# A change to a kernel

A Trainium2 kernel in raw Bass. Each change is traced through the code before it is run; then its result is given, and at the end why.

## The inputs

From the reference program:

~~~python
kernel_name = 'mk_macaron_d1_jaxref_r8_d34b66'
~~~

The reference program's inputs, by name, type and shape:

~~~text
L0_attn_hidden_states: float32 [1, 2048, 512]
L0_attn_Wq: float32 [4096, 512]
L0_attn_Wk: float32 [1024, 512]
L0_attn_Wv: float32 [1024, 512]
L0_attn_Wo: float32 [512, 4096]
L0_attn_Wg: float32 [4096, 512]
L0_attn_Win: float32 [32, 512]
L0_attn_dt_bias: float32 [32]
L0_attn_A_log_bias: float32 [32]
L0_attn_gnorm_w: float32 [128]
L0_ffn_router_weight: float32 [64, 512]
L0_ffn_router_bias: float32 [64]
L0_ffn_expert_bias: float32 [64, 512]
~~~

## The kernel

This version passes the check below. Parts that the changes do not touch are left out, as marked.

~~~python
from contextlib import ExitStack
import numpy as np
import concourse.bass as bass
from concourse import mybir
F32 = mybir.dt.float32
BF16 = mybir.dt.bfloat16
ALU = mybir.AluOpType
ACT = mybir.ActivationFunctionType
AX = mybir.AxisListType
P = 128
HID = 512
KT = HID // P
H, KVH = 32, 8
G = H // KVH
L = 2048
NCH = L // P
BLK = 4
TB = BLK * P
NB = L // TB
NE = 64
TOPK = 8
EPS = 1e-5
FAR = 1.0e30
GW = G * P
NPIECE = 2 + 3 * G
PK, PQ, PV_, PG, PO = 0, 1, 1 + G, 2 + G, 2 + 2 * G
NFILL = 2 + 2 * G
PEEL = 3
FILLS = {0: {"A": 0, "B": 1, "C": 2}, 1: {"A": 3, "B": 4, "C": 5}, 2: {"A": 6, "B": 7}, 3: {"A": 8, "B": 9}}
FILL_BANK = (0, 1, 2, 1, 0, 1, 2, 0, 2, 1)
OUT_BANK = (0, 2, 1, 2)
OUT_BANK_END = {10: 1, 11: 2, 12: 0, 13: 1, 14: 0, 15: 1}
AFTER_FILL = {0: 3, 1: 2, 3: 2, 5: 2, 7: 3, 8: 2}
AFTER_FILL_PEELED = {0: 3, 1: 3, 2: 3, 3: 2, 4: 4, 5: 2, 6: 4, 7: 3}
HI = {9: (0, 1), 10: (2, 3), 11: (4, 5), 12: (6, 7), 13: (8, 9), 17: (10, 11), 18: (12, 13)}
LO_POOL = {n: HI[n][:1] for n in HI}
LO_DVE = {n: HI[n][1:] for n in HI}
LOADS = {3: (0, 1), 9: (2, 3), 10: (4, 5), 11: (6, 7), 12: (8, 9), 13: (10, 11), 17: (12, 13)}
POOL_LO = [i for n in sorted(LO_POOL) for i in LO_POOL[n]]
DVE_LO = [i for n in sorted(LO_DVE) for i in LO_DVE[n]]
def steps(last):
    return range(PEEL, NCH if last else NCH + PEEL)
def weights_at(when, n, last):
    return () if last else when.get(n if n >= PEEL else n + NCH, ())
def filled(n, last):
    return {} if last and n // BLK == NB - 1 else FILLS[n % BLK]
def use_of(b, item):
    return NFILL * b + item
def z_turn(n, last=False):
# ... lines 50 to 55 left out
def out_bank(n, last):
    return OUT_BANK_END[n] if last and n in OUT_BANK_END else OUT_BANK[(n + 2) % BLK]
def cs_event(n):
    return n - (n + 1) // NCH
def in_event(n):
    return n - n // NCH - 1
def build(nc, x, cos, sin, masks, wall, rwt, rb, eb2, wint, dtb, alog, gn, out):
    rows_dram = nc.dram_tensor("rows_dram", (NCH, KVH, GW), F32).ap()
    with ExitStack() as ctx:
        def sb(name, shape, dt=F32):
            return ctx.enter_context(nc.sbuf_tensor(name, shape, dt))
        class Sem:
            def __init__(self, name, per=0, before=0, free=0):
                self.sem = ctx.enter_context(nc.semaphore(name))
                self.per, self.base, self.free = per, before + free, free
            def at(self, g, idx):
                assert self.base + idx >= 0 or (isinstance(g, int) and g * self.per + self.base + idx >= 0), "waits are above zero"
                return g * self.per + (self.base + idx + 1)
        ACC = sb("ACC", [P, NCH, HID])
        XTH = sb("XTH", [P, KT, L], BF16)
        XTL = sb("XTL", [P, KT, L], BF16)
        COS = sb("COS", [P, L])
        SIN = sb("SIN", [P, L])
        WH = sb("WH", [P, NPIECE, HID], BF16)
        WL = sb("WL", [P, NPIECE, HID], BF16)
        STAGE = sb("STAGE", [P, 2, HID])
        EG = sb("EG", [P, NCH * H])
        WJ = sb("WJ", [P, NCH * H])
        DT = sb("DT", [P, NCH * H])
        DCH = sb("DCH", [P, NCH * H])
        NG = sb("NG", [P, NCH * H])
        ROWS = sb("ROWS", [P, 2, GW])
        AFTER = sb("AFTER", [P, P])
        IDF = sb("IDF", [P, P])
        IDB = sb("IDB", [P, P], BF16)
        HALF = sb("HALF", [P, G])
        EPSC = sb("EPSC", [P, G])
        GNH = sb("GNH", [P, 1])
        RWT = sb("RWT", [P, KT, NE])
        RB = sb("RB", [P, NE])
        EBH = sb("EBH", [P, HID], BF16)
        EBL = sb("EBL", [P, HID], BF16)
        BS = sb("BS", [P, 2, BLK, 6])
        MV = sb("MV", [P, 2, BLK, 2])
        VE = sb("VE", [P, 2, BLK])
        RSTD = sb("RSTD", [P, 2, BLK])
        NMR = sb("NMR", [P, 2, BLK])
        BANK = [ctx.enter_context(nc.psum_tensor(f"B{i}", [P, 512], F32)) for i in range(8)]
        RING = (BANK[0], BANK[1], BANK[3])
        B_S, B_PV, B_IN, B_CS, B_T = BANK[2], *BANK[4:8]
        LOGITS, TURNED, MIX, DOTS = BANK[0], BANK[1], BANK[2:6], BANK[6]
        def memory(stack, tensors):
            return [stack.enter_context(nc.sbuf_tensor(name, shape, dt)) for name, shape, dt in tensors]
        with ExitStack() as over:
            MASKS, ONES, DTB, ALOG, SPD, GF, NGT = memory(over, (
                ("MASKS", [P, 3, P], F32), ("ONES", [P, P], F32), ("DTB", [P, H], F32), ("ALOG", [P, H], F32),
                ("SPD", [P, 2, 7, BLK * H], F32), ("GF", [P, NCH * H], F32), ("NGT", [P, NB, P], F32)))
        PF = sb("PF", [P, GW])
        PH = sb("PH", [P, 2, GW], BF16)
        PL = sb("PL", [P, 2, GW], BF16)
        WVF = sb("WVF", [P, G, P])
        WVH = sb("WVH", [P, GW], BF16)
        WVL = sb("WVL", [P, GW], BF16)
        YF = sb("YF", [P, GW])
        SS = sb("SS", [P, G])
        RM = sb("RM", [P, G])
        RR = sb("RR", [P, G])
        ZTH = sb("ZTH", [P, 2, GW], BF16)
        ZTL = sb("ZTL", [P, 2, GW], BF16)
        ST = sb("ST", [P, GW])
        STH = sb("STH", [P, GW], BF16)
        STL = sb("STL", [P, GW], BF16)
        with ExitStack() as over:
            (XN, XNT, LG, MX, MR, NM, EX, SUM, MK, WU, S8, RC, HRC, WS, WN, WHL, WT, WINF, WINH, WINL,
             EBF, GN) = memory(over, (
                ("XN", [P, 2, BLK, HID], F32), ("XNT", [P, BLK, HID], F32),
                ("LG", [P, BLK, NE], F32), ("MX", [P, BLK, TOPK], F32), ("MR", [P, BLK, NE], F32), ("NM", [P, BLK], F32),
                ("EX", [P, BLK, NE], F32), ("SUM", [P, BLK], F32), ("MK", [P, BLK, NE], F32), ("WU", [P, BLK, NE], F32),
                ("S8", [P, BLK], F32), ("RC", [P, BLK], F32), ("HRC", [P, BLK], F32), ("WS", [P, BLK], F32),
                ("WN", [P, BLK, NE], F32), ("WHL", [P, BLK, 2 * NE], BF16), ("WT", [P, BLK, P], BF16),
                ("WINF", [P, KT, H], F32), ("WINH", [P, KT, H], BF16), ("WINL", [P, KT, H], BF16),
                ("EBF", [P, HID], F32), ("GN", [P, 1], F32)))
        QS = sb("QS", [P, 2, TB])
        QF = sb("QF", [P, G, TB])
        QH = sb("QH", [P, 2, G, TB], BF16)
        QL = sb("QL", [P, 2, G, TB], BF16)
        KH = sb("KH", [P, 2, TB], BF16)
        KL = sb("KL", [P, 2, TB], BF16)
        KDH = sb("KDH", [P, 2, TB], BF16)
        KDL = sb("KDL", [P, 2, TB], BF16)
        VF = sb("VF", [P, 2, TB])
        VH = sb("VH", [P, 2, TB], BF16)
        VL = sb("VL", [P, 2, TB], BF16)
        G2 = sb("G2", [P, BLK + 1, GW])
        KF = sb("KF", [P, TB])
        LTF, TRIF = MASKS[:, 0, :], MASKS[:, 1, :]
        ring_full = Sem("ring_full", NB * NFILL)
        ring_free = Sem("ring_free", NB * NFILL)
        out_full = Sem("out_full", NCH, free=2)
        out_free = Sem("out_free", NCH, free=1)
# ... lines 156 to 176 left out
        inter_read = Sem("inter_read", NCH - 1, free=1)
# ... lines 178 to 180 left out
        st_ready = Sem("st_ready", NCH - 1, free=1)
# ... lines 182 to 194 left out
        f_bs, f_xn = ([Sem(f"{n}{w}", 4) for w in range(2)] for n in ("f_bs", "f_xn"))
        f_tp, f_xnt, f_lg, f_mx, f_mr, f_nm, f_ex = (Sem(n, k) for n, k in (
            ("f_tp", 4), ("f_xnt", 4), ("f_lg", 1), ("f_mx", 1), ("f_mr", 1), ("f_nm", 1), ("f_ex", 1)))
        f_gate, f_l = Sem("f_gate", 9), Sem("f_l", 1)
        f_wt, f_wtc, f_mix, f_ax, f_acc = (Sem(n, k) for n, k in (
            ("f_wt", 1), ("f_wtc", 1), ("f_mix", 4), ("f_ax", 4), ("f_acc", 4)))
        f_tp2, f_xth, f_xtl = (Sem(n, 4) for n in ("f_tp2", "f_xth", "f_xtl"))
        d_dot, d_x, d_abs, d_e, d_e2, d_g, d_cum, d_exp, d_wj, d_turned, d_rows = (Sem(n, 1) for n in (
            "d_dot", "d_x", "d_abs", "d_e", "d_e2", "d_g", "d_cum", "d_exp", "d_wj", "d_turned", "d_rows"))
        d_sent, after_ready = Sem("d_sent"), Sem("after_ready")
# ... lines 205 to 224 left out
        def _(sp):
# ... lines 226 to 258 left out
            def step(g, n, last):
                if not (last and n >= NCH - 3):
                    load_rows(g, n + 3)
                for i in weights_at(LOADS, n, last):
                    load_piece(g + 1 if n >= PEEL else g, i, g)
# ... lines 264 to 270 left out
            for k in range(NB - 1):
                sp.wait_ge(f_acc.sem, f_acc.at(NB + k, 3))
                sp.dma_start(out[k], ACC[:, k * BLK:(k + 1) * BLK, :]).then_inc(out_sent.sem, 16)
            for i in range(BLK):
                sp.wait_ge(f_acc.sem, f_acc.at(2 * NB - 1, i))
                sp.dma_start(out[NB - 1][:, i, :], ACC[:, (NB - 1) * BLK + i, :]).then_inc(out_sent.sem, 16)
            sp.wait_ge(out_sent.sem, 16 * (NB - 1 + BLK))
        def chunks_of(f):
            return ACC[:, f % NB * BLK:(f % NB + 1) * BLK, :]
        def dve_stats(dve, w, f, chunks=range(BLK)):
            if w == 0 and f < NB:
                dve.wait_ge(x_landed[f].sem, 16)
            if w == 1:
                dve.wait_ge(f_acc.sem, f_acc.at(f, 3))
            if f:
                dve.wait_ge(f_nmr[w].sem, f_nmr[w].at(f - 1, 0))
            A = chunks_of(f)
            for i in chunks:
                nc.vector.bn_stats(BS[:, w, i, :], A[:, i, :]).then_inc(f_bs[w].sem, 1)
            if BLK - 1 not in chunks:
                return
            dve.wait_ge(f_bs[w].sem, f_bs[w].at(f, BLK - 1))
            for i in range(BLK):
                ins = nc.vector.bn_aggr(MV[:, w, i, :], BS[:, w, i, :])
            ins.then_inc(f_mv[w].sem, 1)
        def pool_rstd(pool, w, f):
            pool.wait_ge(f_mv[w].sem, f_mv[w].at(f, 0))
            if f:
                pool.wait_ge(f_xn[w].sem, f_xn[w].at(f - 1, 3))
            nc.gpsimd.tensor_tensor(VE[:, w, :], MV[:, w, :, 1], EPSC[:, :], ALU.add)
            nc.gpsimd.tensor_scalar(NMR[:, w, :], MV[:, w, :, 0], -1.0, None, ALU.mult).then_inc(f_ve[w].sem, 1)
            pool.wait_ge(f_ve[w].sem, f_ve[w].at(f, 0))
            nc.gpsimd.tensor_tensor(RSTD[:, w, :], VE[:, w, :], HALF[:, 0:BLK], ALU.pow).then_inc(f_rstd[w].sem, 1)
            pool.wait_ge(f_rstd[w].sem, f_rstd[w].at(f, 0))
            nc.gpsimd.tensor_tensor(NMR[:, w, :], NMR[:, w, :], RSTD[:, w, :], ALU.mult).then_inc(f_nmr[w].sem, 1)
        def act_normalise(act, w, f):
            act.wait_ge(f_nmr[w].sem, f_nmr[w].at(f, 0))
            if w == 1:
                act.wait_ge(f_ax.sem, f_ax.at(f, 3))
            elif 2 <= f < NB + 2:
                act.wait_ge(f_tp2.sem, f_tp2.at(min(f - 2, NB - 1), 3))
            elif f >= NB + 2:
                act.wait_ge(f_acc.sem, f_acc.at(f - 2, 3))
            A = chunks_of(f)
            for i in range(BLK):
                nc.scalar.activation(XN[:, f % 2, i, :], A[:, i, :], ACT.Identity, bias=NMR[:, w, i:i + 1],
                                     scale=RSTD[:, w, i:i + 1]).then_inc(f_xn[w].sem, 1)
        def pe_turn(pe, f):
            for i in range(BLK):
                pe.wait_ge(f_xn[0].sem, f_xn[0].at(f, i))
                if 2 <= f < NB:
                    pe.wait_ge(f_xtl.sem, f_xtl.at(f - 2, i))
                elif f >= NB + 2:
                    pe.wait_ge(f_ax.sem, f_ax.at(f - 2, i))
                elif f % NB:
                    pe.wait_ge(f_xnt.sem, f_xnt.at(f - 1, i))
                for k in range(KT):
                    ins = nc.tensor.transpose(MIX[i][:, k * P:(k + 1) * P], XN[:, f % 2, i, k * P:(k + 1) * P], IDF[:, :])
                ins.then_inc(f_tp.sem, 1)
        def act_turned(act, f):
            for i in range(BLK):
                act.wait_ge(f_tp.sem, f_tp.at(f, i))
                nc.scalar.activation(XNT[:, i, :], MIX[i][:, :], ACT.Copy).then_inc(f_xnt.sem, 1)
        def pe_logits(pe, f):
            if f:
                pe.wait_ge(f_l.sem, f_l.at(f - 1, 0))
            for i in range(BLK):
                pe.wait_ge(f_xnt.sem, f_xnt.at(f, i))
                for k in range(KT):
                    ins = nc.tensor.matmul(LOGITS[:, i * NE:(i + 1) * NE], XNT[:, i, k * P:(k + 1) * P], RWT[:, k, :],
                                           start=(k == 0), stop=(k == KT - 1))
            ins.then_inc(f_lg.sem, 1)
        def dve_gate(dve, f):
            dve.wait_ge(f_lg.sem, f_lg.at(f, 0))
            nc.vector.tensor_tensor(LG[:, :, :], LOGITS[:, 0:BLK * NE].rearrange("p (b e) -> p b e", b=BLK),
                                    RB[:, None, :].broadcast_to([P, BLK, NE]), ALU.add).then_inc(f_l.sem, 1)
            dve.wait_ge(f_l.sem, f_l.at(f, 0))
            for i in range(BLK):
                ins = nc.vector.max(MX[:, i, :], LG[:, i, :])
            ins.then_inc(f_mx.sem, 1)
            dve.wait_ge(f_mx.sem, f_mx.at(f, 0))
            nc.vector.tensor_scalar(NM[:, :], MX[:, :, 0], -1.0, None, ALU.mult).then_inc(f_nm.sem, 1)
            for i in range(BLK):
                ins = nc.vector.match_replace(MR[:, i, :], MX[:, i, :], LG[:, i, :], -3.0e38)
            ins.then_inc(f_mr.sem, 1)
            dve.wait_ge(f_mr.sem, f_mr.at(f, 0))
            nc.vector.tensor_tensor(MK[:, :, :], LG[:, :, :], MR[:, :, :], ALU.not_equal).then_inc(f_gate.sem, 1)
            dve.wait_ge(f_gate.sem, f_gate.at(f, 0))
            dve.wait_ge(f_ex.sem, f_ex.at(f, 0))
            nc.vector.tensor_reduce(SUM[:, :], EX[:, :, :], AX.X, ALU.add).then_inc(f_gate.sem, 1)
            nc.vector.tensor_tensor(WU[:, :, :], MK[:, :, :], EX[:, :, :], ALU.mult).then_inc(f_gate.sem, 1)
            dve.wait_ge(f_gate.sem, f_gate.at(f, 1))
            nc.vector.reciprocal(RC[:, :], SUM[:, :]).then_inc(f_gate.sem, 1)
            dve.wait_ge(f_gate.sem, f_gate.at(f, 2))
            nc.vector.tensor_reduce(S8[:, :], WU[:, :, :], AX.X, ALU.add).then_inc(f_gate.sem, 1)
            dve.wait_ge(f_gate.sem, f_gate.at(f, 3))
            nc.vector.tensor_scalar(HRC[:, :], RC[:, :], 0.5, None, ALU.mult).then_inc(f_gate.sem, 1)
            dve.wait_ge(f_gate.sem, f_gate.at(f, 5))
            nc.vector.tensor_tensor(WN[:, :, :], WU[:, :, :], HRC[:, :, None].broadcast_to([P, BLK, NE]), ALU.mult).then_inc(f_gate.sem, 1)
            nc.vector.tensor_tensor(WS[:, :], S8[:, :], HRC[:, :], ALU.mult)
            dve.wait_ge(f_gate.sem, f_gate.at(f, 6))
            nc.vector.tensor_copy(WHL[:, :, 0:NE], WN[:, :, :]).then_inc(f_gate.sem, 1)
            dve.wait_ge(f_gate.sem, f_gate.at(f, 7))
            nc.vector.tensor_tensor(WHL[:, :, NE:2 * NE], WN[:, :, :], WHL[:, :, 0:NE], ALU.subtract).then_inc(f_gate.sem, 1)
        def act_exp(act, f):
            act.wait_ge(f_nm.sem, f_nm.at(f, 0))
            act.wait_ge(f_l.sem, f_l.at(f, 0))
            for i in range(BLK):
                ins = nc.scalar.activation(EX[:, i, :], LG[:, i, :], ACT.Exp, bias=NM[:, i:i + 1])
            ins.then_inc(f_ex.sem, 1)
        def pe_weights(pe, f):
            pe.wait_ge(f_gate.sem, f_gate.at(f, 8))
            WTP = TURNED[:, 0:256].bitcast(BF16)
            for i in range(BLK):
                ins = nc.tensor.transpose(WTP[:, i * P:(i + 1) * P], WHL[:, i, :], IDB[:, :])
            ins.then_inc(f_wt.sem, 1)
        def act_weights(act, f):
            act.wait_ge(f_wt.sem, f_wt.at(f, 0))
            nc.scalar.activation(WT[:, :, :], TURNED[:, 0:256].bitcast(BF16).rearrange("p (b t) -> p b t", b=BLK),
                                 ACT.Copy).then_inc(f_wtc.sem, 1)
        def pe_mix(pe, f):
            pe.wait_ge(f_wtc.sem, f_wtc.at(f, 0))
            for i in range(BLK):
                if (f + 1) % NB:
                    pe.wait_ge(f_xnt.sem, f_xnt.at(f + 1, i))
                nc.tensor.matmul(MIX[i][:, :], WT[:, i, :], EBH[:, :], start=True, stop=False)
                nc.tensor.matmul(MIX[i][:, :], WT[:, i, :], EBL[:, :], start=False, stop=True).then_inc(f_mix.sem, 1)
        def dve_scaled(dve, f):
            A = chunks_of(f)
            dve.wait_ge(f_xn[0].sem, f_xn[0].at(f, 3))
            for i in range(BLK):
                nc.vector.scalar_tensor_tensor(A[:, i, :], XN[:, f % 2, i, :], WS[:, i:i + 1], A[:, i, :],
                                               ALU.mult, ALU.add).then_inc(f_ax.sem, 1)
        def dve_add(dve, f):
            A = chunks_of(f)
            for i in range(BLK):
                dve.wait_ge(f_ax.sem, f_ax.at(f, i))
                dve.wait_ge(f_mix.sem, f_mix.at(f, i))
                nc.vector.tensor_tensor(A[:, i, :], A[:, i, :], MIX[i][:, :], ALU.add).then_inc(f_acc.sem, 1)
        def dve_mixed(dve, f):
            dve.wait_ge(f_xn[0].sem, f_xn[0].at(f, 3))
            for i in range(BLK):
                dve.wait_ge(f_mix.sem, f_mix.at(f, i))
                nc.vector.scalar_tensor_tensor(XN[:, f % 2, i, :], XN[:, f % 2, i, :], WS[:, i:i + 1], MIX[i][:, :],
                                               ALU.mult, ALU.add).then_inc(f_ax.sem, 1)
        def pool_sum(pool, f, i):
            pool.wait_ge(f_ax.sem, f_ax.at(f, i))
            A = chunks_of(f)
            nc.gpsimd.tensor_tensor(A[:, i, :], A[:, i, :], XN[:, f % 2, i, :], ALU.add).then_inc(f_acc.sem, 1)
        def pe_turn2(pe, f):
            for i in range(BLK):
                pe.wait_ge(f_xn[1].sem, f_xn[1].at(f, i))
                pe.wait_ge(f_acc.sem, f_acc.at(f, i))
                for k in range(KT):
                    ins = nc.tensor.transpose(MIX[i][:, k * P:(k + 1) * P], XN[:, f % 2, i, k * P:(k + 1) * P], IDF[:, :])
                ins.then_inc(f_tp2.sem, 1)
        def pe_dt(pe, f):
            for i in range(BLK):
# ... lines 429 to 435 left out
        def act_turned2(act, f):
            for i in range(BLK):
                act.wait_ge(f_tp2.sem, f_tp2.at(f, i))
                nc.scalar.activation(XTH[:, :, f * TB + i * P:f * TB + (i + 1) * P],
                                     MIX[i][:, :].rearrange("p (k t) -> p k t", k=KT), ACT.Copy).then_inc(f_xth.sem, 1)
        def dve_turned2(dve, f):
            for i in range(BLK):
                dve.wait_ge(f_xth.sem, f_xth.at(f, i))
                tok = f * TB + i * P
                nc.vector.tensor_tensor(XTL[:, :, tok:tok + P], MIX[i][:, :].rearrange("p (k t) -> p k t", k=KT),
                                        XTH[:, :, tok:tok + P], ALU.subtract).then_inc(f_xtl.sem, 1)
        BH = BLK * H
        SPX, SPA, SPE, SP2, SPR, SPS, SPY = (SPD[:, :, i, :] for i in range(7))
# ... lines 449 to 510 left out
        def _(pe):
# ... lines 512 to 623 left out
            def turn_z(g, n, last=False):
                pe.wait_ge(turn_free.sem, turn_free.at(g, z_turn(n, last) - 1))
                pe.wait_ge(z_ready.sem, z_ready.at(g, n))
                for h in range(G):
                    ins = nc.tensor.transpose(B_T[:, h * P:(h + 1) * P], YF[:, h * P:(h + 1) * P], IDF[:, :])
                ins.then_inc(zt_full.sem, 1)
            def project_out(g, n, last=False):
                step_n = n + 2
                into = RING[out_bank(n, last)]
                if last and step_n // BLK >= NB - 1:
                    pe.wait_ge(ring_free.sem, ring_free.at(g, use_of(NB - 1, NFILL - 1)))
                    pe.wait_ge(out_free.sem, out_free.at(g, n - 2))
                else:
                    b = step_n // BLK
                    before = {0: use_of(b + 1, PK), 1: use_of(b + 1, PQ + 1), 2: use_of(b + 1, PV_), 3: use_of(b + 1, PG + 2)}[step_n % BLK]
                    pe.wait_ge(ring_free.sem, ring_free.at(g, before))
                pe.wait_ge(zth_ready.sem, zth_ready.at(g, n))
                pe.wait_ge(turn_free.sem, turn_free.at(g, z_turn(n, last)))
                for h in range(G):
                    if n % NCH == 0:
                        pe.wait_ge(wh_ready.sem, wh_ready.at(g, n // NCH * NPIECE + PO + h))
                        signal, k = wl_of(PO + h)
                        pe.wait_ge(signal.sem, signal.at(g, n // NCH * signal.per + k))
                    c = slice(h * P, (h + 1) * P)
                    ins = mm3(into[:, :], ZTH[:, n % 2, c], ZTL[:, n % 2, c], WH[:, PO + h, :], WL[:, PO + h, :], h == 0, h == G - 1)
                ins.then_inc(out_full.sem, 1)
# ... lines 650 to 658 left out
            def step(g, n, last):
                b, s = divmod(n, BLK)
                def slot(x):
                    if x in filled(n, last):
                        fill(g, b + 1, filled(n, last)[x], n, b == NB - 1, g + 1)
                if not (last and n == NCH - 1):
                    scores(g, n + 1)
                slot("A")
                read_state(g, n)
                if n:
                    turn_z(g, n - 1, last)
                attend(g, n)
                if s == 1 and n >= 2:
                    project_out(g, n - 2, last)
                slot("B")
                slot("C")
                if s == 2 and filled(n, last):
                    turn_keys(g, b + 1)
                if s != 1 and n >= 2:
                    project_out(g, n - 2, last)
            for n in range(PEEL):
                step(0, n, False)
            with pe.Fori(0, KVH - 1) as g:
                for n in steps(False):
                    step(g, n, False)
            for n in steps(True):
                step(KVH - 1, n, True)
            turn_z(KVH - 1, NCH - 1, True)
            project_out(KVH - 1, NCH - 2, True)
            pe_turn(pe, NB)
            project_out(KVH - 1, NCH - 1, True)
            pe.wait_ge(out_free.sem, out_free.at(KVH - 1, NCH - 2))
            pe_logits(pe, NB)
            for f in range(NB, 2 * NB):
                if f + 1 < 2 * NB:
                    pe_turn(pe, f + 1)
                if f == NB:
                    pe.wait_ge(out_free.sem, out_free.at(KVH - 1, NCH - 1))
                pe_weights(pe, f)
                pe_mix(pe, f)
                if f + 1 < 2 * NB:
                    pe_logits(pe, f + 1)
        @block.scalar
        def _(act):
            for signal in (decay_ready, ph_ready, qh_ready, ss_ready, sth_ready, wvh_ready):
                act.sem_inc(signal.sem, signal.free)
            act.wait_ge(c_landed.sem, 16 * 9)
            nc.scalar.activation(EBH[:, :], EBF[:, :], ACT.Copy).then_inc(const_act.sem, 1)
            nc.scalar.activation(WINH[:, :, :], WINF[:, :, :], ACT.Copy).then_inc(const_act.sem, 1)
            nc.scalar.activation(ALOG[:, :], ALOG[:, :], ACT.Exp).then_inc(a_ready.sem, 1)
            def split_hi(g, i):
                act.wait_ge(w_landed[i % 2].sem, g * (NPIECE // 2 * 16) + (i // 2 + 1) * 16)
                nc.scalar.activation(WH[:, i, :], STAGE[:, i % 2, :], ACT.Copy).then_inc(wh_ready.sem, 1)
# ... lines 712 to 742 left out
            def keys_hi(g, b):
                act.wait_ge(kt_full.sem, kt_full.at(g, b))
                act.wait_ge(cs_full.sem, cs_full.at(g, cs_event(4 * (b - 1) - 1)))
                nc.scalar.activation(KDH[:, b % 2, :], B_T[:, :], ACT.Copy).then_inc(kdh_ready.sem, 1)
# ... lines 747 to 825 left out
            def step(g, n, last):
# ... lines 827 to 830 left out
                def slot(x):
                    item = now[x]
                    if item < PV_:
                        swap(g, b + 1, item, use_of(b + 1, item))
                    elif item == PV_:
                        values(g, b + 1, use_of(b + 1, item))
                    else:
                        gate(g, b + 1, item - PG, use_of(b + 1, item))
                def next_weights():
                    for i in weights_at(HI, n, last):
                        if n >= PEEL:
                            last_use(g, n, i)
                        split_hi(g + 1 if n >= PEEL else g, i)
                if nxt:
                    p_hi(g, n + 1)
                if s == 1 and now:
                    hi(g, b + 1, back["B"])
# ... lines 848 to 878 left out
                    slot("C")
                if s == 2 and now:
                    keys_hi(g, b + 1)
            for n in range(PEEL):
                step(0, n, False)
            with act.Fori(0, KVH - 1) as g:
                for n in steps(False):
                    step(g, n, False)
            for n in steps(True):
                step(KVH - 1, n, True)
            act_normalise(act, 0, NB)
            zt_hi(KVH - 1, NCH - 1)
            act_turned(act, NB)
            act_normalise(act, 0, NB + 1)
            for f in range(NB, 2 * NB):
                act_exp(act, f)
                if NB + 1 < f + 1 < 2 * NB:
                    act_normalise(act, 0, f + 1)
                if f + 1 < 2 * NB:
                    act_turned(act, f + 1)
                act_weights(act, f)
        @block.gpsimd
        def _(pool):
            for signal in (pl_ready, ql_ready, wvf_ready, wvl_ready, rm_ready):
                pool.sem_inc(signal.sem, signal.free)
            nc.gpsimd.memset(HALF[:, :], -0.5).then_inc(const_pool.sem, 1)
            nc.gpsimd.memset(EPSC[:, :], EPS).then_inc(const_pool.sem, 1)
            pool.wait_ge(const_pool.sem, 2)
            def split_lo(g, i):
# ... lines 908 to 975 left out
            def step(g, n, last):
                b, s = divmod(n, BLK)
                now = filled(n, last)
                nxt = not (last and n == NCH - 1)
                def sine(x):
                    times_sin(g, b + 1, now[x])
                def next_lo():
                    for i in weights_at(LO_POOL, n, last):
                        split_lo(g + 1 if n >= PEEL else g, i)
                if nxt:
                    p_lo(g, n + 1)
                    weighted_v(g, n + 1)
                if s == 1 and now:
                    lo(g, b + 1, FILLS[0]["A"])
                if s == 2 and now:
                    lo(g, b + 1, FILLS[1]["A"])
                    lo(g, b + 1, FILLS[1]["B"])
                if s < 2 and now:
                    sine("A")
                if n % NCH == 2:
                    next_lo()
                if not (last and n >= NCH - 2):
                    mask_rows(g, n + 2)
                inv_rms(g, n)
                if s == 0 and now:
                    sine("B")
                if nxt:
                    wv_lo(g, n + 1)
                if s == 1 and now:
                    sine("B")
                if s == 0 and now:
                    sine("C")
                if n % NCH != 2:
                    next_lo()
            for n in range(PEEL):
                step(0, n, False)
            with pool.Fori(0, KVH - 1) as g:
                for n in steps(False):
                    step(g, n, False)
            for n in steps(True):
                step(KVH - 1, n, True)
            pool_rstd(pool, 0, NB)
            pool_rstd(pool, 0, NB + 1)
            for f in range(NB, 2 * NB):
                if f + 2 < 2 * NB:
                    pool_rstd(pool, 0, f + 2)
                for i in range(BLK if f + 1 < 2 * NB else 0):
                    pool_sum(pool, f, i)
        @block.vector
        def _(dve):
# ... lines 1026 to 1145 left out
            def add_out(g, n, last=False):
                dve.wait_ge(out_full.sem, out_full.at(g, n))
                nc.vector.tensor_tensor(ACC[:, n % NCH, :], ACC[:, n % NCH, :], RING[out_bank(n, last)][:, :], ALU.add).then_inc(out_free.sem, 1)
# ... lines 1149 to 1163 left out
            def step(g, n, last):
# ... lines 1165 to 1169 left out
                def slot(x):
                    if now[x] < PV_:
                        times_cos(g, b + 1, now[x], use(now[x]))
                    else:
                        silu2(g, b + 1, now[x] - PG, use(now[x]))
                def next_lo():
                    for i in weights_at(LO_DVE, n, last):
                        w_lo(g + 1 if n >= PEEL else g, i)
                def add(item):
                    add_sin(g, b + 1, item, use(item))
# ... lines 1180 to 1201 left out
                if s < 2 and now:
                    add(now["A"])
                state_lo(g, n)
                if last and n >= NCH - BLK:
                    dve_stats(dve, 0, NB, (n - NCH + BLK,))
                gated(g, n)
                if s == 1 and n >= PEEL:
                    add_out(g, n - 2, last)
# ... lines 1210 to 1222 left out
                    step(g, n, False)
            for n in steps(True):
                step(KVH - 1, n, True)
            add_out(KVH - 1, NCH - 3, True)
            zt_lo(KVH - 1, NCH - 1)
            add_out(KVH - 1, NCH - 2, True)
            dve_stats(dve, 0, NB + 1)
            add_out(KVH - 1, NCH - 1, True)
            for f in range(NB, 2 * NB):
                dve_gate(dve, f)
                if f + 2 < 2 * NB:
                    dve_stats(dve, 0, f + 2)
                if f + 1 < 2 * NB:
                    dve_mixed(dve, f)
            dve_scaled(dve, 2 * NB - 1)
            dve.wait_ge(f_acc.sem, f_acc.at(2 * NB - 2, 3))
            dve_add(dve, 2 * NB - 1)
def constants():
    f = np.float32
    inv = f(1.0) / np.power(f(10000.0), np.arange(0, P, 2, dtype=f) / f(P), dtype=f)
# ... lines 1243 to 1248 left out
def kernel(**inputs):
# ... lines 1250 to 1273 left out
    aps = [nc.dram_tensor(k, v.shape, mybir.dt.from_np(v.dtype), kind="ExternalInput").ap() for k, v in arrays.items()]
    o = nc.dram_tensor("out", (NB, P, BLK, HID), F32, kind="ExternalOutput").ap()
# ... lines 1276 to 1279 left out
~~~

## The check

Each version is built for the chip and then run in the instruction-level simulator with its race detector on. The run must end, and the outputs must be finite and agree with the reference within bounds. A version can fail by a data race, a semaphore race, a deadlock, NaN or inf, wrong values, a read of memory that it has not written, or a refusal by the build. The simulator fills memory that was never written with NaN and refuses most reads of bytes that still belong to an earlier tile.

## Change 1, to the kernel above

~~~diff
--- before.py
+++ after.py
@@ -29,7 +29,7 @@
 FILLS = {0: {"A": 0, "B": 1, "C": 2}, 1: {"A": 3, "B": 4, "C": 5}, 2: {"A": 6, "B": 7}, 3: {"A": 8, "B": 9}}
 FILL_BANK = (0, 1, 2, 1, 0, 1, 2, 0, 2, 1)
 OUT_BANK = (0, 2, 1, 2)
-OUT_BANK_END = {10: 1, 11: 2, 12: 0, 13: 1, 14: 0, 15: 1}
+OUT_BANK_END = {10: 1, 11: 2, 12: 1, 13: 2, 14: 1, 15: 1}
 AFTER_FILL = {0: 3, 1: 2, 3: 2, 5: 2, 7: 3, 8: 2}
 AFTER_FILL_PEELED = {0: 3, 1: 3, 2: 3, 3: 2, 4: 4, 5: 2, 6: 4, 7: 3}
 HI = {9: (0, 1), 10: (2, 3), 11: (4, 5), 12: (6, 7), 13: (8, 9), 17: (10, 11), 18: (12, 13)}
@@ -72,6 +72,9 @@
                 assert self.base + idx >= 0 or (isinstance(g, int) and g * self.per + self.base + idx >= 0), "waits are above zero"
                 return g * self.per + (self.base + idx + 1)
         ACC = sb("ACC", [P, NCH, HID])
+        with ExitStack() as over:
+            TXN = over.enter_context(nc.sbuf_tensor("TXN", [P, 3, BLK, HID], F32))
+            TXNT = over.enter_context(nc.sbuf_tensor("TXNT", [P, BLK, HID], F32))
         XTH = sb("XTH", [P, KT, L], BF16)
         XTL = sb("XTL", [P, KT, L], BF16)
         COS = sb("COS", [P, L])
@@ -103,7 +106,15 @@
         BANK = [ctx.enter_context(nc.psum_tensor(f"B{i}", [P, 512], F32)) for i in range(8)]
         RING = (BANK[0], BANK[1], BANK[3])
         B_S, B_PV, B_IN, B_CS, B_T = BANK[2], *BANK[4:8]
-        LOGITS, TURNED, MIX, DOTS = BANK[0], BANK[1], BANK[2:6], BANK[6]
+        LOGITS, DOTS = BANK[0], BANK[6]
+        def turned(f):
+            return BANK[1] if f < NB else BANK[3]
+        def mix(f, i):
+            return BANK[2 + i] if f < NB else BANK[(2, 6, 4, 5)[i]]
+        def xn(f, i):
+            return XN[:, f % 2, i, :] if f < NB else TXN[:, (f - NB) % 3, i, :]
+        def xnt(f, i):
+            return XNT[:, i, :] if f < NB else TXNT[:, i, :]
         def memory(stack, tensors):
             return [stack.enter_context(nc.sbuf_tensor(name, shape, dt)) for name, shape, dt in tensors]
         with ExitStack() as over:
@@ -131,7 +142,7 @@
                 ("XN", [P, 2, BLK, HID], F32), ("XNT", [P, BLK, HID], F32),
                 ("LG", [P, BLK, NE], F32), ("MX", [P, BLK, TOPK], F32), ("MR", [P, BLK, NE], F32), ("NM", [P, BLK], F32),
                 ("EX", [P, BLK, NE], F32), ("SUM", [P, BLK], F32), ("MK", [P, BLK, NE], F32), ("WU", [P, BLK, NE], F32),
-                ("S8", [P, BLK], F32), ("RC", [P, BLK], F32), ("HRC", [P, BLK], F32), ("WS", [P, BLK], F32),
+                ("S8", [P, BLK], F32), ("RC", [P, BLK], F32), ("HRC", [P, BLK], F32), ("WS", [P, 2, BLK], F32),
                 ("WN", [P, BLK, NE], F32), ("WHL", [P, BLK, 2 * NE], BF16), ("WT", [P, BLK, P], BF16),
                 ("WINF", [P, KT, H], F32), ("WINH", [P, KT, H], BF16), ("WINL", [P, KT, H], BF16),
                 ("EBF", [P, HID], F32), ("GN", [P, 1], F32)))
@@ -198,6 +209,7 @@
         f_gate, f_l = Sem("f_gate", 9), Sem("f_l", 1)
         f_wt, f_wtc, f_mix, f_ax, f_acc = (Sem(n, k) for n, k in (
             ("f_wt", 1), ("f_wtc", 1), ("f_mix", 4), ("f_ax", 4), ("f_acc", 4)))
+        f_end = Sem("f_end", 4)
         f_tp2, f_xth, f_xtl = (Sem(n, 4) for n in ("f_tp2", "f_xth", "f_xtl"))
         d_dot, d_x, d_abs, d_e, d_e2, d_g, d_cum, d_exp, d_wj, d_turned, d_rows = (Sem(n, 1) for n in (
             "d_dot", "d_x", "d_abs", "d_e", "d_e2", "d_g", "d_cum", "d_exp", "d_wj", "d_turned", "d_rows"))
@@ -272,7 +284,10 @@
                 sp.wait_ge(f_acc.sem, f_acc.at(NB + k, 3))
                 sp.dma_start(out[k], ACC[:, k * BLK:(k + 1) * BLK, :]).then_inc(out_sent.sem, 16)
             for i in range(BLK):
-                sp.wait_ge(f_acc.sem, f_acc.at(2 * NB - 1, i))
+                if i < 2:
+                    sp.wait_ge(f_acc.sem, f_acc.at(2 * NB - 1, i))
+                else:
+                    sp.wait_ge(f_end.sem, f_end.at(0, i - 2))
                 sp.dma_start(out[NB - 1][:, i, :], ACC[:, (NB - 1) * BLK + i, :]).then_inc(out_sent.sem, 16)
             sp.wait_ge(out_sent.sem, 16 * (NB - 1 + BLK))
         def chunks_of(f):
@@ -303,43 +318,53 @@
             nc.gpsimd.tensor_tensor(RSTD[:, w, :], VE[:, w, :], HALF[:, 0:BLK], ALU.pow).then_inc(f_rstd[w].sem, 1)
             pool.wait_ge(f_rstd[w].sem, f_rstd[w].at(f, 0))
             nc.gpsimd.tensor_tensor(NMR[:, w, :], NMR[:, w, :], RSTD[:, w, :], ALU.mult).then_inc(f_nmr[w].sem, 1)
-        def act_normalise(act, w, f):
+        def act_normalise(act, w, f, chunks=range(BLK)):
             act.wait_ge(f_nmr[w].sem, f_nmr[w].at(f, 0))
             if w == 1:
                 act.wait_ge(f_ax.sem, f_ax.at(f, 3))
-            elif 2 <= f < NB + 2:
-                act.wait_ge(f_tp2.sem, f_tp2.at(min(f - 2, NB - 1), 3))
-            elif f >= NB + 2:
-                act.wait_ge(f_acc.sem, f_acc.at(f - 2, 3))
+            elif 2 <= f < NB:
+                act.wait_ge(f_tp2.sem, f_tp2.at(f - 2, 3))
+            elif f >= NB + 3:
+                act.wait_ge(f_acc.sem, f_acc.at(f - 3, 3))
+            elif f >= NB:
+                act.wait_ge(ring_full.sem, ring_full.at(KVH - 1, use_of(NB - 1, NFILL - 1)))
             A = chunks_of(f)
-            for i in range(BLK):
-                nc.scalar.activation(XN[:, f % 2, i, :], A[:, i, :], ACT.Identity, bias=NMR[:, w, i:i + 1],
+            for i in chunks:
+                nc.scalar.activation(xn(f, i), A[:, i, :], ACT.Identity, bias=NMR[:, w, i:i + 1],
                                      scale=RSTD[:, w, i:i + 1]).then_inc(f_xn[w].sem, 1)
-        def pe_turn(pe, f):
-            for i in range(BLK):
+        def pe_turn(pe, f, chunks=range(BLK)):
+            for i in chunks:
                 pe.wait_ge(f_xn[0].sem, f_xn[0].at(f, i))
                 if 2 <= f < NB:
                     pe.wait_ge(f_xtl.sem, f_xtl.at(f - 2, i))
+                elif f == 1:
+                    pe.wait_ge(f_xnt.sem, f_xnt.at(0, i))
+                elif f == NB and i:
+                    pe.wait_ge(f_xnt.sem, f_xnt.at(NB, i - 1))
                 elif f >= NB + 2:
                     pe.wait_ge(f_ax.sem, f_ax.at(f - 2, i))
-                elif f % NB:
-                    pe.wait_ge(f_xnt.sem, f_xnt.at(f - 1, i))
+                into = BANK[0] if f == NB else mix(f, i)
                 for k in range(KT):
-                    ins = nc.tensor.transpose(MIX[i][:, k * P:(k + 1) * P], XN[:, f % 2, i, k * P:(k + 1) * P], IDF[:, :])
+                    ins = nc.tensor.transpose(into[:, k * P:(k + 1) * P], xn(f, i)[:, k * P:(k + 1) * P], IDF[:, :])
                 ins.then_inc(f_tp.sem, 1)
-        def act_turned(act, f):
-            for i in range(BLK):
+        def act_turned(act, f, chunks=range(BLK)):
+            for i in chunks:
                 act.wait_ge(f_tp.sem, f_tp.at(f, i))
-                nc.scalar.activation(XNT[:, i, :], MIX[i][:, :], ACT.Copy).then_inc(f_xnt.sem, 1)
-        def pe_logits(pe, f):
-            if f:
+                if f > NB:
+                    act.wait_ge(f_lg.sem, f_lg.at(f - 1, 0))
+                nc.scalar.activation(xnt(f, i), (BANK[0] if f == NB else mix(f, i))[:, :], ACT.Copy).then_inc(f_xnt.sem, 1)
+        def pe_logits(pe, f, chunks=range(BLK)):
+            if f == NB:
+                pe.wait_ge(f_xnt.sem, f_xnt.at(NB, BLK - 1))
+            elif f:
                 pe.wait_ge(f_l.sem, f_l.at(f - 1, 0))
-            for i in range(BLK):
+            for i in chunks:
                 pe.wait_ge(f_xnt.sem, f_xnt.at(f, i))
                 for k in range(KT):
-                    ins = nc.tensor.matmul(LOGITS[:, i * NE:(i + 1) * NE], XNT[:, i, k * P:(k + 1) * P], RWT[:, k, :],
+                    ins = nc.tensor.matmul(LOGITS[:, i * NE:(i + 1) * NE], xnt(f, i)[:, k * P:(k + 1) * P], RWT[:, k, :],
                                            start=(k == 0), stop=(k == KT - 1))
-            ins.then_inc(f_lg.sem, 1)
+            if BLK - 1 in chunks:
+                ins.then_inc(f_lg.sem, 1)
         def dve_gate(dve, f):
             dve.wait_ge(f_lg.sem, f_lg.at(f, 0))
             nc.vector.tensor_tensor(LG[:, :, :], LOGITS[:, 0:BLK * NE].rearrange("p (b e) -> p b e", b=BLK),
@@ -367,8 +392,10 @@
             nc.vector.tensor_scalar(HRC[:, :], RC[:, :], 0.5, None, ALU.mult).then_inc(f_gate.sem, 1)
             dve.wait_ge(f_gate.sem, f_gate.at(f, 5))
             nc.vector.tensor_tensor(WN[:, :, :], WU[:, :, :], HRC[:, :, None].broadcast_to([P, BLK, NE]), ALU.mult).then_inc(f_gate.sem, 1)
-            nc.vector.tensor_tensor(WS[:, :], S8[:, :], HRC[:, :], ALU.mult)
+            nc.vector.tensor_tensor(WS[:, f % 2, :], S8[:, :], HRC[:, :], ALU.mult)
             dve.wait_ge(f_gate.sem, f_gate.at(f, 6))
+            if f:
+                dve.wait_ge(f_wt.sem, f_wt.at(f - 1, 0))
             nc.vector.tensor_copy(WHL[:, :, 0:NE], WN[:, :, :]).then_inc(f_gate.sem, 1)
             dve.wait_ge(f_gate.sem, f_gate.at(f, 7))
             nc.vector.tensor_tensor(WHL[:, :, NE:2 * NE], WN[:, :, :], WHL[:, :, 0:NE], ALU.subtract).then_inc(f_gate.sem, 1)
@@ -380,49 +407,58 @@
             ins.then_inc(f_ex.sem, 1)
         def pe_weights(pe, f):
             pe.wait_ge(f_gate.sem, f_gate.at(f, 8))
-            WTP = TURNED[:, 0:256].bitcast(BF16)
+            WTP = turned(f)[:, 0:256].bitcast(BF16)
             for i in range(BLK):
                 ins = nc.tensor.transpose(WTP[:, i * P:(i + 1) * P], WHL[:, i, :], IDB[:, :])
             ins.then_inc(f_wt.sem, 1)
         def act_weights(act, f):
             act.wait_ge(f_wt.sem, f_wt.at(f, 0))
-            nc.scalar.activation(WT[:, :, :], TURNED[:, 0:256].bitcast(BF16).rearrange("p (b t) -> p b t", b=BLK),
+            nc.scalar.activation(WT[:, :, :], turned(f)[:, 0:256].bitcast(BF16).rearrange("p (b t) -> p b t", b=BLK),
                                  ACT.Copy).then_inc(f_wtc.sem, 1)
         def pe_mix(pe, f):
             pe.wait_ge(f_wtc.sem, f_wtc.at(f, 0))
             for i in range(BLK):
                 if (f + 1) % NB:
                     pe.wait_ge(f_xnt.sem, f_xnt.at(f + 1, i))
-                nc.tensor.matmul(MIX[i][:, :], WT[:, i, :], EBH[:, :], start=True, stop=False)
-                nc.tensor.matmul(MIX[i][:, :], WT[:, i, :], EBL[:, :], start=False, stop=True).then_inc(f_mix.sem, 1)
-        def dve_scaled(dve, f):
-            A = chunks_of(f)
-            dve.wait_ge(f_xn[0].sem, f_xn[0].at(f, 3))
-            for i in range(BLK):
-                nc.vector.scalar_tensor_tensor(A[:, i, :], XN[:, f % 2, i, :], WS[:, i:i + 1], A[:, i, :],
-                                               ALU.mult, ALU.add).then_inc(f_ax.sem, 1)
+                nc.tensor.matmul(mix(f, i)[:, :], WT[:, i, :], EBH[:, :], start=True, stop=False)
+                nc.tensor.matmul(mix(f, i)[:, :], WT[:, i, :], EBL[:, :], start=False, stop=True).then_inc(f_mix.sem, 1)
         def dve_add(dve, f):
             A = chunks_of(f)
             for i in range(BLK):
                 dve.wait_ge(f_ax.sem, f_ax.at(f, i))
                 dve.wait_ge(f_mix.sem, f_mix.at(f, i))
-                nc.vector.tensor_tensor(A[:, i, :], A[:, i, :], MIX[i][:, :], ALU.add).then_inc(f_acc.sem, 1)
-        def dve_mixed(dve, f):
+                nc.vector.tensor_tensor(A[:, i, :], A[:, i, :], mix(f, i)[:, :], ALU.add).then_inc(f_acc.sem, 1)
+        def dve_scaled(dve, f):
+            A = chunks_of(f)
             dve.wait_ge(f_xn[0].sem, f_xn[0].at(f, 3))
             for i in range(BLK):
+                nc.vector.scalar_tensor_tensor(A[:, i, :], xn(f, i), WS[:, f % 2, i:i + 1], A[:, i, :],
+                                               ALU.mult, ALU.add).then_inc(f_ax.sem, 1)
+        def dve_mixed(dve, f, chunks=range(BLK)):
+            dve.wait_ge(f_xn[0].sem, f_xn[0].at(f, 3))
+            for i in chunks:
                 dve.wait_ge(f_mix.sem, f_mix.at(f, i))
-                nc.vector.scalar_tensor_tensor(XN[:, f % 2, i, :], XN[:, f % 2, i, :], WS[:, i:i + 1], MIX[i][:, :],
+                nc.vector.scalar_tensor_tensor(xn(f, i), xn(f, i), WS[:, f % 2, i:i + 1], mix(f, i)[:, :],
                                                ALU.mult, ALU.add).then_inc(f_ax.sem, 1)
         def pool_sum(pool, f, i):
             pool.wait_ge(f_ax.sem, f_ax.at(f, i))
             A = chunks_of(f)
-            nc.gpsimd.tensor_tensor(A[:, i, :], A[:, i, :], XN[:, f % 2, i, :], ALU.add).then_inc(f_acc.sem, 1)
+            nc.gpsimd.tensor_tensor(A[:, i, :], A[:, i, :], xn(f, i), ALU.add).then_inc(f_acc.sem, 1)
+        def dve_last(dve, f, chunks):
+            A = chunks_of(f)
+            for i in chunks:
+                nc.vector.scalar_tensor_tensor(A[:, i, :], xn(f, i), WS[:, f % 2, i:i + 1], A[:, i, :],
+                                               ALU.mult, ALU.add).then_inc(f_ax.sem, 1)
+            for i in chunks:
+                dve.wait_ge(f_ax.sem, f_ax.at(f, i))
+                dve.wait_ge(f_mix.sem, f_mix.at(f, i))
+                nc.vector.tensor_tensor(A[:, i, :], A[:, i, :], mix(f, i)[:, :], ALU.add).then_inc(f_end.sem, 1)
         def pe_turn2(pe, f):
             for i in range(BLK):
                 pe.wait_ge(f_xn[1].sem, f_xn[1].at(f, i))
                 pe.wait_ge(f_acc.sem, f_acc.at(f, i))
                 for k in range(KT):
-                    ins = nc.tensor.transpose(MIX[i][:, k * P:(k + 1) * P], XN[:, f % 2, i, k * P:(k + 1) * P], IDF[:, :])
+                    ins = nc.tensor.transpose(mix(f, i)[:, k * P:(k + 1) * P], XN[:, f % 2, i, k * P:(k + 1) * P], IDF[:, :])
                 ins.then_inc(f_tp2.sem, 1)
         def pe_dt(pe, f):
             for i in range(BLK):
@@ -437,12 +473,12 @@
             for i in range(BLK):
                 act.wait_ge(f_tp2.sem, f_tp2.at(f, i))
                 nc.scalar.activation(XTH[:, :, f * TB + i * P:f * TB + (i + 1) * P],
-                                     MIX[i][:, :].rearrange("p (k t) -> p k t", k=KT), ACT.Copy).then_inc(f_xth.sem, 1)
+                                     mix(f, i)[:, :].rearrange("p (k t) -> p k t", k=KT), ACT.Copy).then_inc(f_xth.sem, 1)
         def dve_turned2(dve, f):
             for i in range(BLK):
                 dve.wait_ge(f_xth.sem, f_xth.at(f, i))
                 tok = f * TB + i * P
-                nc.vector.tensor_tensor(XTL[:, :, tok:tok + P], MIX[i][:, :].rearrange("p (k t) -> p k t", k=KT),
+                nc.vector.tensor_tensor(XTL[:, :, tok:tok + P], mix(f, i)[:, :].rearrange("p (k t) -> p k t", k=KT),
                                         XTH[:, :, tok:tok + P], ALU.subtract).then_inc(f_xtl.sem, 1)
         BH = BLK * H
         SPX, SPA, SPE, SP2, SPR, SPS, SPY = (SPD[:, :, i, :] for i in range(7))
@@ -632,7 +668,7 @@
                 into = RING[out_bank(n, last)]
                 if last and step_n // BLK >= NB - 1:
                     pe.wait_ge(ring_free.sem, ring_free.at(g, use_of(NB - 1, NFILL - 1)))
-                    pe.wait_ge(out_free.sem, out_free.at(g, n - 2))
+                    pe.wait_ge(out_free.sem, out_free.at(g, n - (1 if n == NCH - 1 else 2)))
                 else:
                     b = step_n // BLK
                     before = {0: use_of(b + 1, PK), 1: use_of(b + 1, PQ + 1), 2: use_of(b + 1, PV_), 3: use_of(b + 1, PG + 2)}[step_n % BLK]
@@ -664,7 +700,13 @@
                 if not (last and n == NCH - 1):
                     scores(g, n + 1)
                 slot("A")
+                if last and n == NCH - 3:
+                    pe_turn(pe, NB, (0,))
                 read_state(g, n)
+                if last and n in (NCH - 3, NCH - 2):
+                    pe_turn(pe, NB, (n - NCH + 4,))
+                if last and n == NCH - 1:
+                    pe_logits(pe, NB, (0,))
                 if n:
                     turn_z(g, n - 1, last)
                 attend(g, n)
@@ -676,6 +718,10 @@
                     turn_keys(g, b + 1)
                 if s != 1 and n >= 2:
                     project_out(g, n - 2, last)
+                if last and n == NCH - 2:
+                    pe_turn(pe, NB, (3,))
+                if last and n == NCH - 1:
+                    pe_logits(pe, NB, (1, 2, 3))
             for n in range(PEEL):
                 step(0, n, False)
             with pe.Fori(0, KVH - 1) as g:
@@ -685,19 +731,19 @@
                 step(KVH - 1, n, True)
             turn_z(KVH - 1, NCH - 1, True)
             project_out(KVH - 1, NCH - 2, True)
-            pe_turn(pe, NB)
-            project_out(KVH - 1, NCH - 1, True)
-            pe.wait_ge(out_free.sem, out_free.at(KVH - 1, NCH - 2))
-            pe_logits(pe, NB)
             for f in range(NB, 2 * NB):
                 if f + 1 < 2 * NB:
+                    if f == NB:
+                        pe.wait_ge(st_ready.sem, st_ready.at(KVH - 1, cs_event(NCH - 2)))
+                        pe.wait_ge(inter_read.sem, inter_read.at(KVH - 1, in_event(NCH - 1)))
                     pe_turn(pe, f + 1)
+                    pe_logits(pe, f + 1)
                 if f == NB:
-                    pe.wait_ge(out_free.sem, out_free.at(KVH - 1, NCH - 1))
+                    pe.wait_ge(out_free.sem, out_free.at(KVH - 1, NCH - 3))
                 pe_weights(pe, f)
                 pe_mix(pe, f)
-                if f + 1 < 2 * NB:
-                    pe_logits(pe, f + 1)
+                if f == NB:
+                    project_out(KVH - 1, NCH - 1, True)
         @block.scalar
         def _(act):
             for signal in (decay_ready, ph_ready, qh_ready, ss_ready, sth_ready, wvh_ready):
@@ -841,6 +887,13 @@
                         if n >= PEEL:
                             last_use(g, n, i)
                         split_hi(g + 1 if n >= PEEL else g, i)
+                if last and n == NCH - 4:
+                    act_normalise(act, 0, NB, (0, 1, 2))
+                if last and n == NCH - 3:
+                    act_turned(act, NB, (0,))
+                    act_normalise(act, 0, NB, (3,))
+                if last and n in (NCH - 3, NCH - 2):
+                    act_turned(act, NB, (n - NCH + 4,))
                 if nxt:
                     p_hi(g, n + 1)
                 if s == 1 and now:
@@ -879,6 +932,8 @@
                     slot("C")
                 if s == 2 and now:
                     keys_hi(g, b + 1)
+                if last and n == NCH - 2:
+                    act_turned(act, NB, (3,))
             for n in range(PEEL):
                 step(0, n, False)
             with act.Fori(0, KVH - 1) as g:
@@ -886,17 +941,15 @@
                     step(g, n, False)
             for n in steps(True):
                 step(KVH - 1, n, True)
-            act_normalise(act, 0, NB)
+            act_normalise(act, 0, NB + 1)
             zt_hi(KVH - 1, NCH - 1)
-            act_turned(act, NB)
-            act_normalise(act, 0, NB + 1)
             for f in range(NB, 2 * NB):
-                act_exp(act, f)
-                if NB + 1 < f + 1 < 2 * NB:
-                    act_normalise(act, 0, f + 1)
                 if f + 1 < 2 * NB:
                     act_turned(act, f + 1)
+                act_exp(act, f)
                 act_weights(act, f)
+                if f + 2 < 2 * NB:
+                    act_normalise(act, 0, f + 2)
         @block.gpsimd
         def _(pool):
             for signal in (pl_ready, ql_ready, wvf_ready, wvl_ready, rm_ready):
@@ -1007,6 +1060,10 @@
                     sine("C")
                 if n % NCH != 2:
                     next_lo()
+                if last and n == 2 * BLK + 2:
+                    pool_rstd(pool, 0, NB)
+                if last and n == NCH - 2:
+                    pool_rstd(pool, 0, NB + 1)
             for n in range(PEEL):
                 step(0, n, False)
             with pool.Fori(0, KVH - 1) as g:
@@ -1014,12 +1071,10 @@
                     step(g, n, False)
             for n in steps(True):
                 step(KVH - 1, n, True)
-            pool_rstd(pool, 0, NB)
-            pool_rstd(pool, 0, NB + 1)
             for f in range(NB, 2 * NB):
                 if f + 2 < 2 * NB:
                     pool_rstd(pool, 0, f + 2)
-                for i in range(BLK if f + 1 < 2 * NB else 0):
+                for i in range(BLK if f + 1 < 2 * NB else 2):
                     pool_sum(pool, f, i)
         @block.vector
         def _(dve):
@@ -1202,8 +1257,12 @@
                 if s < 2 and now:
                     add(now["A"])
                 state_lo(g, n)
-                if last and n >= NCH - BLK:
-                    dve_stats(dve, 0, NB, (n - NCH + BLK,))
+                if last and BLK + 2 <= n < 2 * BLK + 2:
+                    dve_stats(dve, 0, NB, (n - BLK - 2,))
+                if last and 2 * BLK + 2 <= n < 3 * BLK + 2:
+                    dve_stats(dve, 0, NB + 1, (n - 2 * BLK - 2,))
+                if last and n == NCH - 1:
+                    add_out(g, NCH - 3, True)
                 gated(g, n)
                 if s == 1 and n >= PEEL:
                     add_out(g, n - 2, last)
@@ -1223,20 +1282,21 @@
                     step(g, n, False)
             for n in steps(True):
                 step(KVH - 1, n, True)
-            add_out(KVH - 1, NCH - 3, True)
+            dve_stats(dve, 0, NB + 2, (0, 1))
+            dve_gate(dve, NB)
             zt_lo(KVH - 1, NCH - 1)
             add_out(KVH - 1, NCH - 2, True)
-            dve_stats(dve, 0, NB + 1)
+            dve_stats(dve, 0, NB + 2, (2, 3))
+            dve_mixed(dve, NB)
+            dve_gate(dve, NB + 1)
             add_out(KVH - 1, NCH - 1, True)
-            for f in range(NB, 2 * NB):
-                dve_gate(dve, f)
-                if f + 2 < 2 * NB:
-                    dve_stats(dve, 0, f + 2)
-                if f + 1 < 2 * NB:
-                    dve_mixed(dve, f)
-            dve_scaled(dve, 2 * NB - 1)
-            dve.wait_ge(f_acc.sem, f_acc.at(2 * NB - 2, 3))
-            dve_add(dve, 2 * NB - 1)
+            dve_stats(dve, 0, NB + 3)
+            dve_mixed(dve, NB + 1)
+            dve_gate(dve, NB + 2)
+            dve_gate(dve, NB + 3)
+            dve_mixed(dve, NB + 2)
+            dve_mixed(dve, NB + 3, (0, 1))
+            dve_last(dve, NB + 3, (2, 3))
 def constants():
     f = np.float32
     inv = f(1.0) / np.power(f(10000.0), np.arange(0, P, 2, dtype=f) / f(P), dtype=f)
~~~

### Trace

1. The hunks, in order.
   - `OUT_BANK_END` changes for 12, 13, 14.
   - TXN and TXNT are overlaid on XTH/XTL.
   - `turned`, `mix`, `xn`, `xnt` choose banks and buffers by f.
   - WS gains a 2-slot axis, and `f_end` is added.
   - SP's last two output chunks wait on `f_end`.
   - `act_normalise`, `pe_turn`, `act_turned`, `pe_logits` take chunks and get new waits.
   - The gate waits on `f_wt`, and `dve_last` is new.
   - `project_out(15)` waits `out_free(14)`.
   - PE, ACT, Pool and DVE get tail work inside steps 6..15, and their tails are reordered.

2. Space. TXN is 3·4·512·4 = 24 KiB and TXNT 8 KiB. XTH and XTL are 4·2048·2 = 16 KiB each, so the overlay is exact. Could TXN overwrite XTH while fills read it? `act_normalise` for f=4 waits `ring_full.at(KVH - 1, use_of(NB - 1, NFILL - 1))`, use 39, the last fill of the last head. The Trainium skill's TensorE page says matmuls complete in program order, so all earlier fill reads are over. Closed.

3. Gate buffers overlay Q/K. Bytes from QS: XN 0-16K, XNT 16-24K, LG from 24K, WT ending near 32.3K. These meet QL slot 1, KH, KL and KDH. `dve_gate(NB)` now runs before `zt_lo(15)`, but it waits `f_lg(4)`, set by logits issued after `attend` of step 15 on PE. The PE readers are finished by then. G2 starts at 44K and is untouched.

4. Out banks. Outputs 10..15 go to B1, B3, B1, B3, B1, B1. Each of 10..14 waits `out_free(n-2)`, the previous output in the same bank. 15 follows 14 in B1 and waits `out_free(14)`. `project_out(10)` has also waited `ring_free` use 39, so B0 is free of fills when `pe_turn(NB, (0,))` writes it in step 13.

5. B0 in steps 13..15. Chunk i>0 waits `f_xnt.at(NB, i - 1)`, so ACT has read the previous chunk. `pe_logits(NB, ...)` waits `f_xnt.at(NB, BLK - 1)` before putting logits there. A later `start` clears only bits, and the earlier groups are complete.

6. Does step 13 deadlock? ACT's `act_turned(NB, (1,))` waits for PE's transpose after `read_state(13)`. The bodies of `read_state` and `state_hi` are left out, so what it needs is not visible. The printed tail order shows no cycle. `act_turned(NB,(3,))` ends ACT step 14 and its transpose ends PE step 14, before either step 15.

7. Statistics. f=4 chunks 0..3 are read in steps 6..9, and `pool_rstd` runs in step 10. f=5 chunks 4..7 are read in steps 10..13, and Pool runs in step 14. `dve_stats` for f=5 waits `f_nmr(4)` from the end of Pool's step 10, whose `f_mv(4)` came in DVE's step 9. `pool_rstd(NB+1)` also waits `f_xn(4,3)`, produced in ACT step 13. These agree.

8. Entering the f loop, `pe_turn(5)` writes B2, B6, B4, B5. `st_ready` (cs_event(14) = 14) guards B6 and `inter_read` (event 14) guards B5. `turn_z(15)` has waited `z_ready`, which follows the B_PV read. `pe_weights(4)` into B3 waits `out_free(13)`, the last B3 reader. `act_turned(5)` waits `f_lg(4)` before overwriting TXNT.

9. The DVE tail has `add_out(KVH - 1, NCH - 1, True)`, then `dve_stats(dve, 0, NB + 3)`. Is ACC[15] settled before `bn_stats` reads it? `add_out` increments `out_free`, but DVE never waits `out_free(15)`. `f_nmr(6)` stems from statistics issued earlier. Only three `bn_stats`, with no wait among them, lie between. The old order put whole gates with waits there. The skill's VectorE page says the drain does not make a same-engine read-after-write safe, though one intervening op removed the stale read when measured. With a strict detector this is unordered; on hardware it is probably benign. It stays open as a possible race.

10. MIX banks for f=4 to 6. `pe_mix(5)` overwrites banks that `dve_mixed(4)` reads. `pe_turn(6)`, earlier on PE, waits `f_ax.at(4, i)`, which closes it. For `pe_mix(6)`, `pe_turn(7)` waits `f_ax(5, i)`, closed too.

11. Last trip, f=7. PE skips `pe_turn`, because `f + 1 < 2 * NB` is false. It runs `pe_weights(7)`, waiting `f_gate(7,8)`, then `pe_mix(7)`, waiting `f_wtc(7)`. The `f_xnt` wait is skipped because `(f + 1) % NB` is 0. So what makes PE wait until `dve_mixed(6)` has read `mix(6, i)`? For f=6 and f=7 the banks are the same: 2, 6, 4, 5. Formerly `dve_mixed(6)` preceded `dve_gate(7)` on DVE, so `f_gate(7,8)` carried that order. The new tail is:
   - `dve_gate(dve, NB + 2)`
   - `dve_gate(dve, NB + 3)`
   - `dve_mixed(dve, NB + 2)`

   `f_gate(7,8)` is therefore incremented before `dve_mixed(6)` is even issued.

12. Could another wait cover it? `pe_weights(7)` has only `f_gate`; `act_weights(7)` has only `f_wt(7)`. ACT's f=7 trip runs `act_exp(7)` on `f_nm` and `f_l`, both set inside gate 7. `act_normalise(7)` waited `f_acc(4,3)`, which concerns f=4. None involves `f_ax(6)`. After gate 7, DVE starts four 512-column reads of B2, B6, B4, B5. PE meanwhile needs four small transposes, one ACT copy, and then writes the same banks from i=0. The accesses are unordered and close in time. If PE wins, chunks of f=6 get f=7's mix.

13. Remaining places. WS with two slots protects f=6's scale while gate 7 writes slot 1. WHL is guarded by `f_wt(f-1)`. `f_acc(7,0..1)` from Pool and `f_end` for chunks 2 and 3 match the SP waits. `xn(7)` reuses slot 0 after `f_acc(4,3)`.

14. Weighing. No deadlock was found in the printed lines. The ACC[15] read in step 9 is met first, but depends on how strictly same-engine order is judged. The MIX banks in steps 11 and 12 are unordered between PE and DVE on every schedule: a PSUM write against a read of the same banks. The forecast is a data race, with wrong values only as its consequence.

Verdict before the run: it fails with a data race (chance of passing: 3 in 100).

### Result

The version failed with a data race.

~~~text
RaceCondition: Single-core race (core 0)
READ(ACC) without proper synchronization with prior op WRITE(ACC) which is DVE instruction #3061, but this READ is only synchronized with DVE instructions through #3059.
Prior Instruction I-11032 : DVE TensorTensor wait:S[out_full]>=130 out=[dt.float32@ACC_set+7680:[[8192, 128], [1, 512]]] in=[dt.float32@ACC_set+7680:[[8192, 128], [1, 512]], dt.float32@B1_set:[[512, 128], [1, 512]]] op=AluOpType.add  update:S[out_free]++1
Current Instruction I-11037 : DVE BNStats out=[dt.float32@BS_set+18:[[48, 128], [1, 6]]] in=[dt.float32@ACC_set+7680:[[8192, 128], [1, 512]]]  update:S[f_bs0]++1
~~~

## Trying a fix

Step 9 found this: `add_out(KVH - 1, NCH - 1, True)` is #3061, whose write of `ACC[15]` chunk 3's `bn_stats` reads, synchronized only through #3059. A DVE wait on `out_free(15)` supplies the order. Steps 11 and 12's unordered `pe_mix(7)` also needs `f_ax(6, i)`.

~~~diff
--- before.py
+++ after.py
@@ -421,4 +421,6 @@
                 if (f + 1) % NB:
                     pe.wait_ge(f_xnt.sem, f_xnt.at(f + 1, i))
+                elif f > NB:
+                    pe.wait_ge(f_ax.sem, f_ax.at(f - 1, i))
                 nc.tensor.matmul(mix(f, i)[:, :], WT[:, i, :], EBH[:, :], start=True, stop=False)
                 nc.tensor.matmul(mix(f, i)[:, :], WT[:, i, :], EBL[:, :], start=False, stop=True).then_inc(f_mix.sem, 1)
@@ -1291,4 +1293,5 @@
             dve_gate(dve, NB + 1)
             add_out(KVH - 1, NCH - 1, True)
+            dve.wait_ge(out_free.sem, out_free.at(KVH - 1, NCH - 1))
             dve_stats(dve, 0, NB + 3)
             dve_mixed(dve, NB + 1)
~~~

The `out_free` wait asks for 129, the count that the add itself reaches. In `pe_mix(7)` each bank now waits for `dve_mixed(6)` to read it; that read needs only `pe_mix(6)`, earlier on PE, so no cycle forms. `f_ax` still counts four per trip, two of them from `dve_last` for f=7. The main risk is another fault in the reordered tail that the early stop hid; the printed waits there agree, so passing is likely. Chance of passing: 85 in 100.

The patched version passed the check.

The run confirms that the patched version passes; it was not run on a chip. The words "needs only `pe_mix(6)`" above are too narrow. `dve_mixed(6)` also waits for `f_xn[0]` of f = 6, and it stands behind `dve_gate(dve, NB + 3)` on DVE, whose waits need `pe_logits(7)`, `pe_weights(6)` and `act_exp(7)`. All of these come before `pe_mix(7)`, so there is still no cycle. That the adds bring `out_free` to 129, and that f = 0 to 3 each give `f_ax` four counts, rests partly on left-out calls. The patch cures the reported pair with a real DVE wait. It also makes the other three f = 7 `bn_stats`, which do not read the add's chunk, wait for it. The `f_ax` line adds the order missing in steps 11 and 12. That line was not run alone, so the pass does not prove it needed. The reordered tail stays.

## Why change 1 failed

The rule that decides, from the message and the Trainium skill's VectorE page: with no explicit drain between the two, a same-engine read-after-write needs a wait. Queue position on DVE is not enough. Before the change, two gates, with their waits, stood between `add_out(KVH - 1, NCH - 1, True)` and the f = 7 statistics. That page also measured one intervening DVE op removing the stale read, so harm on a chip from this pair is unsettled.

The trace in hindsight. Step 9's open doubt is settled for the checker. Step 14 saw that this read is met first, but rested the verdict on the MIX banks of steps 11 and 12.

The MIX fault also holds in the printed code. No message names it, since the run stopped earlier.

Step 6 left open what `read_state` needs, because its body is left out. The patched version's run ended, so no deadlock arises there.

To carry over. When a tail is reordered on VectorE, check for each reader that a wait which covers its same-engine producer, or an explicit drain, still stands between them: for example a wait on the producer's own semaphore or, as in the gates, one on the semaphore of a later instruction of that engine. Check too which cross-engine orders had been carried only by the old queue position, as `f_gate` did for the MIX banks.
